# A change to a kernel

A Trainium2 kernel in raw Bass. Each change is traced through the code before it is run; then its result is given, and at the end why.

## The inputs

From the reference program:

~~~python
kernel_name = 'mk_flamingo_gated_d1_seqx_r2_9a48d0'
~~~

The reference program's inputs, by name, type and shape:

~~~text
x: float32 [16, 224, 512]
ctx_1024: float32 [16, 750, 512]
g_xattn: float32 [1]
g_ffn: float32 [1]
L0_ffn_gate_w: float32 [512, 8]
L0_ffn_w1: float32 [8, 512, 256]
L0_ffn_w2: float32 [8, 256, 512]
L0_ffn_w3: float32 [8, 512, 256]
~~~

## The kernel

This version passes the check below. Parts that the changes do not touch are left out, as marked.

~~~python
import concourse.bass as bass
from concourse import mybir
from contextlib import ExitStack
import numpy as np
F32 = mybir.dt.float32
F16 = mybir.dt.float16
I32 = mybir.dt.int32
U32 = mybir.dt.uint32
ALU = mybir.AluOpType
ACT = mybir.ActivationFunctionType
AX = mybir.AxisListType
B, S, D = 16, 224, 512
C = 750
E, HID, TOPK = 8, 256, 2
T = B * S
EPS = 1e-5
X_BITS = 10
TOP = 15
BIAS, MANT = 127, 23
HID_BITS = TOP - 2 * ((D - 1).bit_length() + TOP)
PARTS = ((0, 0), (0, 1), (1, 0))
A_BITS = -(D.bit_length() // 2)
ROOT = (BIAS + 1) // 2
P = 128
TT = S // 2
CR, NC = 125, 6
NQ = NC // 2
CS = CR + 1
KD = D // P
KH = HID // P
EB = T // P
TRASH = E * EB
NB = (T * TOPK) // P + E - 1
PEEL = 3
AHEAD = 2
NBM = NB + AHEAD
RING = 6
assert (NB - AHEAD - 1) % RING == 0
def hold(eng, sem, value):
    eng.wait_ge(sem, value)
    eng.nop(nofuse=True)
def later(i, n):
    return not isinstance(i, int) or i >= n
class Seq:
    def __init__(self, eng, sem, base=0):
        self.eng, self.sem, self.base, self.n = eng, sem, base, 0
    def done(self, ins):
        self.n += 1
        return ins.then_inc(self.sem, 1)
    def hold(self):
        hold(self.eng, self.sem, self.base + self.n)
    def settle(self):
        self.eng.wait_ge(self.sem, self.base + self.n)
def build(nc, x, ctx, g_xattn, g_ffn, gate_w, w1, w2, w3, out):
    xf_dram = nc.dram_tensor("xf_rows", (T + P, D), F32).ap()
    table = nc.dram_tensor("route_table", ((TRASH + 1) * P, 2), I32).ap()
    st = ExitStack()
    with st:
        def sb(name, shape, dt=F32):
            return st.enter_context(nc.sbuf_tensor(name, shape, dt))
        def ps(name, shape, dt=F32):
            return st.enter_context(nc.psum_tensor(name, shape, dt))
        def sem(name):
            return st.enter_context(nc.semaphore(name))
        w13 = sb("w13", [P, E * KD * 2 * 2 * HID], F16)
        w2s = sb("w2s", [P, E * KH * 2 * D], F16)
        w_raw = sb("w_raw", [P, KD * HID])
        w_sum = sb("w_sum", [P, 1])
        w_gsum = sb("w_gsum", [P, 1])
        w_exp = sb("w_exp", [P, 1], I32)
        w_expf = sb("w_expf", [P, 1])
        w_s = sb("w_s", [P, 1], I32)
        w_inv = sb("w_inv", [P, 3, E], I32)
        w1_s = sb("w1_s", [P, E])
        q_tmp = sb("q_tmp", [P, 2, E])
        Q = sb("Q", [P, E * 3])
        cols = [sb(f"cols{u}", [P, 3]) for u in range(2)]
        gate = sb("gate", [P, KD, E])
# ... lines 79 to 88 left out
        g_tanh = sb("g_tanh", [P, 2])
        ctx_raw = sb("ctx_raw", [P, NC, D])
        ctx_part = [[sb(f"ctx_part{u}{h}", [CR, NC, D], F16) for h in range(2)] for u in range(2)]
        ctxT_buf = [sb(f"ctxT{u}", [P, 2 * KD * NC * CS], F16) for u in range(2)]
        ctxT = [b[:, :].rearrange("p (g c) -> p g c", g=2 * KD) for b in ctxT_buf]
        ctx_sum = sb("ctx_sum", [P, 1])
        ctx_gsum = sb("ctx_gsum", [P, 1])
        ctx_exp = sb("ctx_exp", [P, 1], I32)
        ctx_expf = sb("ctx_expf", [P, 1])
        ctx_s = [sb(f"ctx_s{u}", [P, 1], I32) for u in range(2)]
        ctx_inv = sb("ctx_inv", [P, 1], I32)
        a_s = [sb(f"a_s{u}", [P, 1]) for u in range(2)]
        h_s = [sb(f"h_s{u}", [P, 1]) for u in range(2)]
        o_s = [sb(f"o_s{u}", [P, 1]) for u in range(2)]
        x_sb = [sb(f"x{u}", [TT, 2, D]) for u in range(2)]
        xn = sb("xn", [TT, 2, D])
        xnT = [sb(f"xnT{u}", [P, 2, KD, S], F16) for u in range(2)]
# ... lines 106 to 111 left out
        mv1 = sb("mv1", [TT, 2, 2])
# ... lines 113 to 120 left out
        M = sb("M", [TT, 2, E])
        R = sb("R", [TT, 2, E])
# ... lines 123 to 128 left out
        pos_f = sb("pos_f", [TT, 2 * TOPK])
        pos_i = [sb(f"pos_i{u}", [TT, 2 * TOPK], I32) for u in range(2)]
        route = [sb(f"route{u}", [TT, 2, TOPK, 2], I32) for u in range(2)]
        cnt_i = sb("cnt_i", [1, E], I32)
        nblk = sb("nblk", [1, E])
        first = sb("first", [1, E + 1])
        gap = sb("gap", [1, E])
        bidx = sb("bidx", [1, NBM])
        m_e = sb("m_e", [1, NBM])
        m_r = sb("m_r", [1, NBM])
        m_t = sb("m_t", [1, NBM])
        bmap = sb("bmap", [1, 2, NBM], I32)
        meta = [sb(f"meta{n}", [P, 2], I32) for n in range(RING)]
        score = [meta[n][:, 1:2].bitcast(F32) for n in range(RING)]
        words = [b[:, :].bitcast(I32) for b in ctxT_buf]
        init_i = words[1][:, 0:TRASH + 1]
# ... lines 145 to 159 left out
        dve_seq = sem("dve_seq")
        tanh_ready = sem("tanh_ready")
        table_ready = sem("table_ready")
        x_loaded = [sem(f"x_loaded{u}") for u in range(2)]
        ctx_loaded = [sem(f"ctx_loaded{q}") for q in range(NQ)]
        ctx_sum_ready, ctx_gsum_ready, ctx_scaled = (sem(n) for n in ("ctx_sum_ready", "ctx_gsum_ready", "ctx_scaled"))
        ctx_high, ctx_split = sem("ctx_high"), sem("ctx_split")
        a_high, a_split, xn_high = sem("a_high"), sem("a_split"), sem("xn_high")
        w_loaded, w_sum_ready, w_gsum_ready, w_scaled = (sem(n) for n in ("w_loaded", "w_sum_ready", "w_gsum_ready", "w_scaled"))
        w_high, w_split, q_ready, cols_ready = (sem(n) for n in ("w_high", "w_split", "q_ready", "cols_ready"))
        ctxT_made, ctxT_ready = sem("ctxT_made"), sem("ctxT_ready")
        h_made, a_ready, attn_part = sem("h_made"), sem("a_ready"), sem("attn_part")
        xn_ready = sem("xn_ready")
        small_made, small_ready = sem("small_made"), sem("small_ready")
        x2_ready, xf_ready = sem("x2_ready"), sem("xf_ready")
        mv1_ready, mv2_ready, rstd1_ready, rstd2_ready = (sem(n) for n in ("mv1_ready", "mv2_ready", "rstd1_ready", "rstd2_ready"))
# ... lines 176 to 188 left out
        hhT_made, hhT_ready = sem("hhT_made"), sem("hhT_ready")
        y_made, y_ready = sem("y_made"), sem("y_ready")
        added = sem("added")
        def batches(eng, body, seq=None, steps=0):
            for i in range(PEEL):
                body(i, i % 2, i // 2)
            pairs = (B - 1 - PEEL) // 2
            with eng.Fori(0, pairs) as it:
                if seq:
                    total, seq.base, seq.n = seq.base + seq.n, it * steps + (seq.base + seq.n), 0
                body(it * 2 + PEEL, PEEL % 2, it + PEEL // 2)
                body(it * 2 + (PEEL + 1), (PEEL + 1) % 2, it + (PEEL + 1) // 2)
                if seq:
                    assert seq.n == steps, seq.n
            if seq:
                seq.base, seq.n = total + pairs * steps, 0
            body(B - 1, (B - 1) % 2, (B - 1) // 2)
        def weight_at(kind, e, part):
            if kind == 2:
                return w2s[:, bass.ds(e * (KH * 2 * D), KH * 2 * D)].rearrange("p (k h n) -> p k h n", k=KH, h=2)[:, :, part, :]
            return w13[:, bass.ds(e * (KD * 4 * HID), KD * 4 * HID)].rearrange("p (k h n) -> p k h n", k=KD, h=2)[:, :, part, kind * HID:(kind + 1) * HID]
        def first_matrix(body, i, u, h):
            if not later(i, 1):
                body(0, 2, E - 1)
            elif u:
                body(h * 3 + 1, 0, h)
            else:
                body(h * 3, 2, h - 1)
        def second_matrix(body, i, u, h):
            if u:
                body(h * 3 + 2, 1, h)
# ... lines 220 to 227 left out
        def _(sp):
            def load_x(i, u):
                sp.dma_start(x_sb[u][:, :, :], x[bass.ds(i * S, S), :].rearrange("(t p) d -> p t d", p=TT)).then_inc(x_loaded[u], 16)
            def load_ctx(i, q):
                sp.dma_start(ctx_raw[0:CR, 2 * q:2 * q + 2, :],
                             ctx[bass.ds(i * C + 2 * q * CR, 2 * CR), :].rearrange("(c p) d -> p c d", p=CR)).then_inc(ctx_loaded[q], 16)
# ... lines 234 to 256 left out
            def store_norm(j):
                sp.wait_ge(xf_ready, j * 2 + 2)
                sp.dma_start(xf_dram[bass.ds(j * S, S), :].rearrange("(t p) d -> p t d", p=TT), xf[:, :, :]).then_inc(xf_stored, 16)
            def step(i, u, h, load_two=True):
                last = isinstance(i, int) and i == B - 1
                if later(i, 1):
                    store_rows(i - 1)
                    if not last:
                        load_x(i + 1, 1 - u)
                    store_norm(i - 1)
                if load_two:
                    for q in range(NQ - 1):
                        sp.wait_ge(ctx_split, i * NQ + (NQ + q + 1))
                        load_ctx(i + 2, q)
                second_matrix(load_weight, i, u, h)
                if load_two:
                    sp.wait_ge(ctx_split, i * NQ + 2 * NQ)
                    load_ctx(i + 2, NQ - 1)
                if not last:
                    first_matrix(load_weight, i + 1, 1 - u, h + u)
            for i in range(PEEL):
                step(i, i % 2, i // 2)
# ... lines 279 to 305 left out
        def _(pool):
# ... lines 307 to 326 left out
            seq.done(g.tensor_copy(ident16[:, :], ident[:, :]))
            def inv_std(mv, at, ready, out_ready, n):
                hold(pool, ready, n)
                seq.done(g.tensor_scalar(ve[:, at:at + 2], mv[:, :, 1], EPS, None, ALU.add))
                seq.hold()
                g.tensor_tensor(rstd[:, at:at + 2], ve[:, at:at + 2], neg_half[:, at:at + 2], ALU.pow).then_inc(out_ready, 1)
            def max_over_partitions(dst, src, ready, out_ready, n):
                hold(pool, ready, n)
                g.partition_all_reduce(dst, src, P, bass.bass_isa.ReduceOp.max).then_inc(out_ready, 1)
            def weight_sum(n, kind, e):
                max_over_partitions(w_gsum[:, :], w_sum[:, :], w_sum_ready, w_gsum_ready, n + 1)
            def exps(j):
                hold(pool, dl_ready, j + 1)
                g.tensor_tensor(ex[:, :, :].rearrange("p t e -> p (t e)"), euler[:, :], dl[:, :, :].rearrange("p t e -> p (t e)"), ALU.pow).then_inc(ex_ready, 1)
            def send_routes(j, v):
                hold(pool, route_ready, j + 1)
                for t in range(2):
                    for k in range(TOPK):
                        m = t * TOPK + k
                        g.indirect_dma_start(out=table, out_offset=bass.IndirectOffsetOnAxis(ap=pos_i[v][:, m:m + 1], axis=0),
                                             in_=route[v][:, t, k, :], in_offset=None).then_inc(routed[v], 16)
            max_over_partitions(ctx_gsum[:, :], ctx_sum[:, :], ctx_sum_ready, ctx_gsum_ready, 1)
            inv_std(mv1, 0, mv1_ready, rstd1_ready, 1)
            pool.wait_ge(table_ready, 48)
            def step(i, u, h):
                last = isinstance(i, int) and i == B - 1
                if not last:
                    max_over_partitions(ctx_gsum[:, :], ctx_sum[:, :], ctx_sum_ready, ctx_gsum_ready, i + 2)
                if later(i, 1):
                    inv_std(mv2, 2, mv2_ready, rstd2_ready, i)
                first_matrix(weight_sum, i, u, h)
                if later(i, 2):
                    exps(i - 2)
                if not last:
                    inv_std(mv1, 0, mv1_ready, rstd1_ready, i + 2)
                second_matrix(weight_sum, i, u, h)
                if later(i, 2):
                    send_routes(i - 2, u)
            batches(pool, step, seq, 4)
            inv_std(mv2, 2, mv2_ready, rstd2_ready, B)
            for j in (B - 2, B - 1):
                exps(j)
                send_routes(j, j % 2)
            pool.wait_ge(phase2, 1)
            for v in range(2):
                pool.wait_ge(routed[v], 16 * 2 * TOPK * B // 2)
# ... lines 373 to 391 left out
            for u in range(2):
                pool.wait_ge(gathered[u], 16 * ((NBM + 1 - u) // 2))
            pool.wait_ge(added, 16 * NB)
        @block.scalar
        def _(act):
            a = nc.scalar
            act.wait_ge(small_loaded, 48)
            a.activation(g_tanh[:, :], g_raw[:, :], ACT.Tanh).then_inc(tanh_ready, 1)
            def ctx_squares(i, u):
                for q in range(NQ):
                    hold(act, ctx_loaded[q], i * 16 + 16)
                if later(i, 2):
                    hold(act, attn_part, i * NQ - NQ)
                a.activation(ctx_part[u][0][:, :, :], ctx_raw[0:CR, :, :], ACT.Square, accum_out=ctx_sum[0:CR, :]).then_inc(ctx_sum_ready, 1)
            def weight_squares(n, kind, e):
                hold(act, w_loaded, n * 16 + 16)
                a.activation(weight_at(kind, e, 0), w_raw[:, :].rearrange("p (k n) -> p k n", k=(KD, KD, KH)[kind]), ACT.Square,
                             accum_out=w_sum[:, :]).then_inc(w_sum_ready, 1)
            def ctx_high_part(i, u, q):
                if q == 0:
                    hold(act, ctx_scaled, i + 1)
                    hold(act, ctx_sum_ready, i + 1)
                c = slice(2 * q, 2 * q + 2)
                a.activation(ctx_part[u][0][:, c, :], ctx_raw[0:CR, c, :], ACT.Copy, scale=ctx_s[u][0:CR, :].bitcast(F32)).then_inc(ctx_high, 1)
            def ctxT_out(i, u, c):
                act.wait_ge(ctxT_made, i * NC + c + 1)
                a.activation(ctxT[u][:, :, c * CS:c * CS + CR], T_half[c % 2], ACT.Copy).then_inc(ctxT_ready, 1)
            def gelu(i, u, q):
                n, m = i * NQ + q, (u + q) % 2
                act.wait_ge(h_made, n + 1)
                if later(i, 1) or q == 2:
                    act.wait_ge(a_split, n - 1)
                a.activation(a_f[m][:, :], H_ps[m][0:CR, 0:2 * S], ACT.Gelu_apprx_tanh, scale=h_s[u][0:CR, :]).then_inc(a_ready, 1)
                act.wait_ge(a_ready, n + 1)
                if later(i, 1):
                    act.wait_ge(attn_part, n + 1 - NQ)
                a.activation(a_part[0][:, 2 * q:2 * q + 2, :].rearrange("p c s -> p (c s)"), a_f[m][:, :], ACT.Copy, scale=a_s[u][0:CR, :]).then_inc(a_high, 1)
            def xfT_out(idx, t):
                act.wait_ge(small_made, idx + 1)
                a.activation(xfT[:, t, :, :], X_ps[:, 0:KD * TT].rearrange("p (k r) -> p k r", k=KD), ACT.Copy).then_inc(small_ready, 1)
            def xnT_high(idx, u, t):
                act.wait_ge(small_made, idx + 1)
                a.activation(xnT[u][:, 0, :, t * TT:(t + 1) * TT], X_ps[:, 0:KD * TT].rearrange("p (k r) -> p k r", k=KD), ACT.Copy, scale=2.0 ** X_BITS).then_inc(xn_high, 1)
            def weight_high(n, kind, e):
                hold(act, w_scaled, n + 1)
                hold(act, w_sum_ready, n + 1)
                a.activation(weight_at(kind, e, 0), w_raw[:, :].rearrange("p (k n) -> p k n", k=(KD, KD, KH)[kind]), ACT.Copy, scale=w_s[:, :].bitcast(F32)).then_inc(w_high, 1)
            act.wait_ge(pool_seq, POOL_START)
            ctx_squares(0, 0)
            for q in range(NQ):
                ctx_high_part(0, 0, q)
            for c in range(NC):
                ctxT_out(0, 0, c)
            for t in range(2):
                xnT_high(t, 0, t)
            act.wait_ge(table_ready, 48)
            def step(i, u, h):
                last = isinstance(i, int) and i == B - 1
                if not last:
                    ctx_squares(i + 1, 1 - u)
                first_matrix(weight_squares, i, u, h)
                gelu(i, u, 0)
                gelu(i, u, 1)
                if not last:
                    ctx_high_part(i + 1, 1 - u, 0)
                gelu(i, u, 2)
                if not last:
                    ctx_high_part(i + 1, 1 - u, 1)
                if later(i, 1):
                    for t in range(2):
                        xfT_out(i * 4 + t, t)
                first_matrix(weight_high, i, u, h)
                if not last:
                    for c in range(2):
                        ctxT_out(i + 1, 1 - u, c)
                    ctx_high_part(i + 1, 1 - u, 2)
                    for t in range(2):
                        xnT_high(i * 4 + 2 + t, 1 - u, t)
                second_matrix(weight_squares, i, u, h)
                if not last:
                    for c in range(2, NC):
                        ctxT_out(i + 1, 1 - u, c)
                second_matrix(weight_high, i, u, h)
            batches(act, step)
            for t in range(2):
                xfT_out((B - 1) * 4 + 2 + t, t)
            def rows_high(b, u):
                act.wait_ge(xgT_made, b + 1)
                a.activation(xgT[u][0], T_ps[u][:, :], ACT.Copy, scale=2.0 ** X_BITS).then_inc(xgT_high, 1)
            def hid_high(b):
                act.wait_ge(hhT_made, b + 1)
# ... lines 483 to 505 left out
        def _(dve):
# ... lines 507 to 512 left out
            def norm_stats(src, mv, ready):
# ... lines 514 to 516 left out
                for t in range(2):
                    last = v.bn_aggr(mv[:, t, :], stats[:, t, :])
                    if t == 0:
                        seq.done(last)
                last.then_inc(ready, 1)
            def scale_from(gmax, exp, expf, inv, s):
                seq.done(v.tensor_scalar(exp, gmax.bitcast(I32), MANT + 1, None, ALU.logical_shift_right))
                seq.settle()
                seq.done(v.tensor_scalar(expf, exp, float(ROOT), float(1 << MANT), ALU.add, ALU.mult))
                seq.settle()
                seq.done(v.tensor_scalar(inv, expf, float((TOP - 1) << MANT), None, ALU.subtract))
                return v.tensor_scalar(s, expf, -1.0, float((2 * BIAS + TOP - 1) << MANT), ALU.mult, ALU.add)
            def context_scale(i, u):
                dve.wait_ge(ctx_gsum_ready, i + 1)
                seq.done(scale_from(ctx_gsum[:, :], ctx_exp[:, :], ctx_expf[:, :], ctx_inv[:, :], ctx_s[u][:, :]))
                seq.settle()
                inv = ctx_inv[:, :].bitcast(F32)
                seq.done(v.tensor_scalar(a_s[u][:, :], ctx_s[u][:, :].bitcast(F32), 2.0 ** A_BITS, None, ALU.mult))
                seq.done(v.tensor_scalar(o_s[u][:, :], inv, inv, g_tanh[:, 0:1], ALU.mult, ALU.mult))
                seq.settle()
                seq.done(v.tensor_scalar(o_s[u][:, :], o_s[u][:, :], 2.0 ** -A_BITS, None, ALU.mult))
                seq.settle()
                v.tensor_scalar(h_s[u][:, :], inv, 2.0 ** -X_BITS, None, ALU.mult).then_inc(ctx_scaled, 1)
            def context_low(i, u, q):
                dve.wait_ge(ctx_high, i * NQ + q + 1)
                c = slice(2 * q, 2 * q + 2)
                v.scalar_tensor_tensor(ctx_part[u][1][:, c, :], ctx_raw[0:CR, c, :], ctx_s[u][0:CR, :].bitcast(F32), ctx_part[u][0][:, c, :],
                                       ALU.mult, ALU.subtract).then_inc(ctx_split, 1)
            def a_low(i, u, q):
                m = (u + q) % 2
                dve.wait_ge(a_high, i * NQ + q + 1)
                c = slice(2 * q, 2 * q + 2)
                high, low = (a_part[h][:, c, :].rearrange("p c s -> p (c s)") for h in range(2))
                v.scalar_tensor_tensor(low, a_f[m][:, :], a_s[u][0:CR, :], high, ALU.mult, ALU.subtract).then_inc(a_split, 1)
            def stats1(i, u, n_x):
                dve.wait_ge(x_loaded[u], n_x)
                norm_stats(x_sb[u], mv1, mv1_ready)
            def norm1(i, u):
                dve.wait_ge(mv1_ready, i + 1)
                dve.wait_ge(rstd1_ready, i + 1)
                if later(i, 1):
                    dve.wait_ge(small_made, i * 4 - 4 if later(i, 2) else 2)
                for t in range(2):
                    v.tensor_scalar(xn[:, t, :], x_sb[u][:, t, :], mv1[:, t, 0:1], rstd[:, t:t + 1], ALU.subtract, ALU.mult).then_inc(xn_ready, 1)
            def xnT_low(i, idx, u, t):
                dve.wait_ge(xn_high, i * 2 + t + 1)
                src = X_ps[:, 0:KD * TT].rearrange("p (k r) -> p k r", k=KD)
                high, low = (xnT[u][:, h, :, t * TT:(t + 1) * TT] for h in range(2))
                v.scalar_tensor_tensor(low, src, 2.0 ** X_BITS, high, ALU.mult, ALU.subtract).then_inc(small_ready, 1)
# ... lines 566 to 574 left out
            def norm2(j):
                dve.wait_ge(mv2_ready, j + 1)
                dve.wait_ge(rstd2_ready, j + 1)
                if later(j, 1):
                    dve.wait_ge(xf_stored, j * 16)
                    dve.wait_ge(small_made, j * 4 + 2)
                for t in range(2):
                    v.tensor_scalar(xf[:, t, :], x2[:, t, :], mv2[:, t, 0:1], rstd[:, 2 + t:3 + t], ALU.subtract, ALU.mult).then_inc(xf_ready, 1)
# ... lines 583 to 633 left out
                seq.done(v.reduce_sum(pos_f[:, :], pos_o[:, :, :, :].rearrange("p t k e -> p (t k) e"), AX.X))
                seq.settle()
                seq.done(v.tensor_copy(pos_i[u][:, :], pos_f[:, :]))
            def weight_scale(n, kind, e):
                dve.wait_ge(w_gsum_ready, n + 1)
                scale_from(w_gsum[:, :], w_exp[:, :], w_expf[:, :], w_inv[:, kind, bass.ds(e, 1)], w_s[:, :]).then_inc(w_scaled, 1)
                if kind == 0:
                    dve.wait_ge(w_scaled, n + 1)
                    seq.done(v.tensor_copy(w1_s[:, bass.ds(e, 1)], w_s[:, :].bitcast(F32)))
            def weight_low(n, kind, e):
                dve.wait_ge(w_high, n + 1)
                part = [weight_at(kind, e, h) for h in range(2)]
                v.scalar_tensor_tensor(part[1], w_raw[:, :].rearrange("p (k n) -> p k n", k=(KD, KD, KH)[kind]), w_s[:, :].bitcast(F32), part[0],
                                       ALU.mult, ALU.subtract).then_inc(w_split, 1)
            dve.wait_ge(tanh_ready, 1)
            stats1(0, 0, 16)
            context_scale(0, 0)
            context_low(0, 0, 0)
            norm1(0, 0)
            for q in range(1, NQ):
# ... lines 654 to 656 left out
            def step(i, u, h):
                last = isinstance(i, int) and i == B - 1
                j, w = i - 1, 1 - u
                if later(i, 1):
                    residual(j, w)
                    stats2(j)
                if later(i, 2):
                    route_top(i - 2)
                if not last:
                    context_scale(i + 1, w)
                first_matrix(weight_scale, i, u, h)
                a_low(i, u, 0)
                if later(i, 1):
                    norm2(j)
                a_low(i, u, 1)
                if not last:
                    stats1(i + 1, w, (h + u) * 16 + 16)
                    context_low(i + 1, w, 0)
                if later(i, 2):
                    route_pos(i - 2, u, h - 1)
                a_low(i, u, 2)
                if not last:
                    context_low(i + 1, w, 1)
                    norm1(i + 1, w)
                first_matrix(weight_low, i, u, h)
                if not last:
                    context_low(i + 1, w, 2)
                    for t in range(2):
                        xnT_low(i + 1, i * 4 + 2 + t, w, t)
                second_matrix(weight_scale, i, u, h)
                if later(i, 2):
                    route_scores(i - 2, u)
                second_matrix(weight_low, i, u, h)
# ... lines 690 to 719 left out
            seq.done(v.tensor_copy(bmap[:, 0, :], m_e[:, :]))
            one(v.tensor_scalar(bmap[:, 1, :], m_r[:, :], float(TRASH), None, ALU.add))
            v.engine_nop().then_inc(map_ready, 1)
            inv = w_inv[:, :, :].bitcast(F32)
            Qe = Q[:, :].rearrange("p (e c) -> p e c", c=3)
            seq.done(v.tensor_scalar(Qe[:, :, 0], inv[:, 0, :], 2.0 ** -X_BITS, None, ALU.mult))
            seq.done(v.tensor_scalar(Qe[:, :, 2], w1_s[:, :], 2.0 ** (HID_BITS - X_BITS), None, ALU.mult))
# ... lines 727 to 755 left out
        def _(pe):
            t_ = nc.tensor
            pe.wait_ge(pool_seq, POOL_START)
            def trans_ctx(i, u, c):
                n = i * NC + c
                pe.wait_ge(ctx_split, i * NQ + c // 2 + 1)
                if later(i, 1) or c >= 2:
                    pe.wait_ge(ctxT_ready, n - 1)
                for h in range(2):
                    for k in range(KD):
                        ins = t_.transpose(T_half[c % 2][:, h * KD + k, :], ctx_part[u][h][:, c, k * P:(k + 1) * P], ident16[0:CR, 0:CR])
                ins.then_inc(ctxT_made, 1)
# ... lines 768 to 785 left out
            def attend(i, u, q):
                pe.wait_ge(a_split, i * NQ + q + 1)
                if q == 0 and later(i, 1):
                    pe.wait_ge(x2_ready, i * 2)
                for c in (2 * q, 2 * q + 1):
                    for t in range(2):
                        for ha, hc in PARTS:
                            ins = t_.matmul(O_ps[t][0:TT, :], a_part[ha][:, c, t * TT:(t + 1) * TT], ctx_part[u][hc][:, c, :],
                                            start=c == 0 and (ha, hc) == PARTS[0], stop=c == NC - 1 and (ha, hc) == PARTS[-1])
                ins.then_inc(attn_part, 1)
            def rows_norm2(j, idx, t):
                pe.wait_ge(xf_ready, j * 2 + t + 1)
                small_trans(idx, xf[:, t, :])
            def rows_norm1(i, idx, t):
                pe.wait_ge(xn_ready, i * 2 + t + 1)
                small_trans(idx, xn[:, t, :])
            def logits(j):
                pe.wait_ge(small_ready, 4 * B if isinstance(j, int) and j == B - 1 else j * 4 + 6)
                if later(j, 1):
                    pe.wait_ge(pos_read, j)
                for t in range(2):
                    for k in range(KD):
                        ins = t_.matmul(lg_ps[:, t * E:(t + 1) * E], xfT[:, t, k, :], gate[:, k, :], start=k == 0, stop=k == KD - 1)
                ins.then_inc(logits_made, 1)
            def rank(j):
                pe.wait_ge(mask_ready, j + 1)
                if later(j, 1):
                    pe.wait_ge(pos_read, j)
                t_.matmul(rk_ps, lower[:, :], M[:, :, :].rearrange("p t e -> p (t e)"), start=True, stop=False)
                t_.matmul(rk_ps, ones[:, 0:TT], R[:, :, :].rearrange("p t e -> p (t e)"), start=False, stop=True).then_inc(rank_made, 1)
# ... lines 816 to 819 left out
                rows_norm1(0, t, t)
            def step(i, u, h):
                last = isinstance(i, int) and i == B - 1
                scores(i, u, 0)
                scores(i, u, 1)
                attend(i, u, 0)
                if later(i, 2):
                    rank(i - 2)
                scores(i, u, 2)
                if later(i, 1):
                    rows_norm2(i - 1, i * 4, 0)
                attend(i, u, 1)
                if later(i, 1):
                    rows_norm2(i - 1, i * 4 + 1, 1)
                if not last:
                    for c in range(2):
                        trans_ctx(i + 1, 1 - u, c)
                if later(i, 1):
                    logits(i - 1)
                if not last:
                    rows_norm1(i + 1, i * 4 + 2, 0)
                attend(i, u, 2)
                if not last:
                    rows_norm1(i + 1, i * 4 + 3, 1)
                    for c in range(2, NC):
                        trans_ctx(i + 1, 1 - u, c)
            batches(pe, step)
            rank(B - 2)
            for t in range(2):
# ... lines 849 to 886 left out
            def expert(b):
                return pe.value_load(bmap[0:1, 0, bass.ds(b, 1)], min_val=0, max_val=E - 1)
# ... lines 889 to 902 left out
            blocks(pe, step2)
            trans_hid(NB - 1)
            down(NB - 1, (NB - 1) % 2, expert(NB - 1), False)
DVE_STEPS = 84
POOL_START = 17
_INS = ['x', 'ctx_1024', 'g_xattn', 'g_ffn', 'L0_ffn_gate_w', 'L0_ffn_w1', 'L0_ffn_w2', 'L0_ffn_w3']
def kernel(**inputs):
# ... lines 910 to 913 left out
    for name in _INS:
# ... lines 915 to 918 left out
        args.append(nc.dram_tensor(f"in_{name}", a.shape, mybir.dt.from_np(a.dtype), kind="ExternalInput").ap())
    args.append(nc.dram_tensor("out_rows", (T + P, D), F32, kind="ExternalOutput").ap())
# ... lines 921 to 924 left out
~~~

## The check

Each version is built for the chip and then run in the instruction-level simulator with its race detector on. The run must end, and the outputs must be finite and agree with the reference within bounds. A version can fail by a data race, a semaphore race, a deadlock, NaN or inf, wrong values, a read of memory that it has not written, or a refusal by the build. The simulator fills memory that was never written with NaN and refuses most reads of bytes that still belong to an earlier tile. The race detector takes semaphore waits and drains, with what follows from them, as order. Queue order serves between TensorE's matmuls and transposes, except in the row-tile case below; on another engine it does not order a compute instruction's write after an earlier compute instruction's read, whatever the distance. It also counts as data races, when nothing orders them, two engines on one PSUM bank and 32-partition quadrant, reads included; two matmuls from different row tiles of one tiling mode into one bank and quadrant; and two Pool instructions in which different Q7 cores both read or both write the same 16 partitions, the cores being counted from each operand's start partition. A wait on an engine's compute instruction covers its earlier compute instructions. Most reads of SBUF or PSUM bytes last written under another tensor's name are refused, padding included.

## Change 1, to the kernel above

~~~diff
--- before.py
+++ after.py
@@ -67,12 +67,10 @@
         w_raw = sb("w_raw", [P, KD * HID])
         w_sum = sb("w_sum", [P, 1])
         w_gsum = sb("w_gsum", [P, 1])
-        w_exp = sb("w_exp", [P, 1], I32)
-        w_expf = sb("w_expf", [P, 1])
         w_s = sb("w_s", [P, 1], I32)
         w_inv = sb("w_inv", [P, 3, E], I32)
         w1_s = sb("w1_s", [P, E])
-        q_tmp = sb("q_tmp", [P, 2, E])
+        q_tmp = w_raw[:, 0:2 * E].rearrange("p (n e) -> p n e", n=2)
         Q = sb("Q", [P, E * 3])
         cols = [sb(f"cols{u}", [P, 3]) for u in range(2)]
         gate = sb("gate", [P, KD, E])
@@ -91,15 +89,19 @@
         ctx_part = [[sb(f"ctx_part{u}{h}", [CR, NC, D], F16) for h in range(2)] for u in range(2)]
         ctxT_buf = [sb(f"ctxT{u}", [P, 2 * KD * NC * CS], F16) for u in range(2)]
         ctxT = [b[:, :].rearrange("p (g c) -> p g c", g=2 * KD) for b in ctxT_buf]
-        ctx_sum = sb("ctx_sum", [P, 1])
-        ctx_gsum = sb("ctx_gsum", [P, 1])
-        ctx_exp = sb("ctx_exp", [P, 1], I32)
-        ctx_expf = sb("ctx_expf", [P, 1])
+        squares = [sb(f"squares{n}", [P, KD * HID], F16) for n in range(2)]
+        ctx_sum = sb("ctx_sum", [P, NQ])
+        ctx_gsum = sb("ctx_gsum", [P, NQ])
+        ctx_max = sb("ctx_max", [P, 1])
+        exp_i = sb("exp_i", [P, 1], I32)
+        exp_f = sb("exp_f", [P, 1])
         ctx_s = [sb(f"ctx_s{u}", [P, 1], I32) for u in range(2)]
-        ctx_inv = sb("ctx_inv", [P, 1], I32)
-        a_s = [sb(f"a_s{u}", [P, 1]) for u in range(2)]
-        h_s = [sb(f"h_s{u}", [P, 1]) for u in range(2)]
-        o_s = [sb(f"o_s{u}", [P, 1]) for u in range(2)]
+        ctx_inv = [sb(f"ctx_inv{u}", [P, 1], I32) for u in range(2)]
+        tanh_a = sb("tanh_a", [P, 1])
+        factors = sb("factors", [P, 6])
+        a_s = [factors[:, u:u + 1] for u in range(2)]
+        h_s = [factors[:, 2 + u:3 + u] for u in range(2)]
+        o_s = [factors[:, 4 + u:5 + u] for u in range(2)]
         x_sb = [sb(f"x{u}", [TT, 2, D]) for u in range(2)]
         xn = sb("xn", [TT, 2, D])
         xnT = [sb(f"xnT{u}", [P, 2, KD, S], F16) for u in range(2)]
@@ -129,16 +131,13 @@
         pos_f = sb("pos_f", [TT, 2 * TOPK])
         pos_i = [sb(f"pos_i{u}", [TT, 2 * TOPK], I32) for u in range(2)]
         route = [sb(f"route{u}", [TT, 2, TOPK, 2], I32) for u in range(2)]
-        cnt_i = sb("cnt_i", [1, E], I32)
-        nblk = sb("nblk", [1, E])
-        first = sb("first", [1, E + 1])
-        gap = sb("gap", [1, E])
+        nblk, first, gap = (xn[0:1, 1, n * 16:n * 16 + w] for n, w in enumerate((E, E + 1, E)))
+        cnt_i = xn[0:1, 1, 48:48 + E].bitcast(I32)
         bidx = sb("bidx", [1, NBM])
-        m_e = sb("m_e", [1, NBM])
-        m_r = sb("m_r", [1, NBM])
-        m_t = sb("m_t", [1, NBM])
+        m_e, m_r, m_t = (xn[0:1, 0, n * NBM:(n + 1) * NBM] for n in range(3))
         bmap = sb("bmap", [1, 2, NBM], I32)
-        meta = [sb(f"meta{n}", [P, 2], I32) for n in range(RING)]
+        meta_all = sb("meta", [P, RING, 2], I32)
+        meta = [meta_all[:, n, :] for n in range(RING)]
         score = [meta[n][:, 1:2].bitcast(F32) for n in range(RING)]
         words = [b[:, :].bitcast(I32) for b in ctxT_buf]
         init_i = words[1][:, 0:TRASH + 1]
@@ -163,6 +162,7 @@
         x_loaded = [sem(f"x_loaded{u}") for u in range(2)]
         ctx_loaded = [sem(f"ctx_loaded{q}") for q in range(NQ)]
         ctx_sum_ready, ctx_gsum_ready, ctx_scaled = (sem(n) for n in ("ctx_sum_ready", "ctx_gsum_ready", "ctx_scaled"))
+        factors_ready, w1_kept = sem("factors_ready"), sem("w1_kept")
         ctx_high, ctx_split = sem("ctx_high"), sem("ctx_split")
         a_high, a_split, xn_high = sem("a_high"), sem("a_split"), sem("xn_high")
         w_loaded, w_sum_ready, w_gsum_ready, w_scaled = (sem(n) for n in ("w_loaded", "w_sum_ready", "w_gsum_ready", "w_scaled"))
@@ -263,15 +263,16 @@
                     store_rows(i - 1)
                     if not last:
                         load_x(i + 1, 1 - u)
-                    store_norm(i - 1)
                 if load_two:
                     for q in range(NQ - 1):
                         sp.wait_ge(ctx_split, i * NQ + (NQ + q + 1))
                         load_ctx(i + 2, q)
-                second_matrix(load_weight, i, u, h)
+                if later(i, 1):
+                    store_norm(i - 1)
                 if load_two:
                     sp.wait_ge(ctx_split, i * NQ + 2 * NQ)
                     load_ctx(i + 2, NQ - 1)
+                second_matrix(load_weight, i, u, h)
                 if not last:
                     first_matrix(load_weight, i + 1, 1 - u, h + u)
             for i in range(PEEL):
@@ -330,11 +331,28 @@
                 seq.done(g.tensor_scalar(ve[:, at:at + 2], mv[:, :, 1], EPS, None, ALU.add))
                 seq.hold()
                 g.tensor_tensor(rstd[:, at:at + 2], ve[:, at:at + 2], neg_half[:, at:at + 2], ALU.pow).then_inc(out_ready, 1)
-            def max_over_partitions(dst, src, ready, out_ready, n):
-                hold(pool, ready, n)
-                g.partition_all_reduce(dst, src, P, bass.bass_isa.ReduceOp.max).then_inc(out_ready, 1)
-            def weight_sum(n, kind, e):
-                max_over_partitions(w_gsum[:, :], w_sum[:, :], w_sum_ready, w_gsum_ready, n + 1)
+            def scale_from(gmax, inv, s):
+                seq.done(g.tensor_scalar(exp_i[:, :], gmax.bitcast(I32), 0.5 ** (MANT + 1), None, ALU.mult))
+                seq.hold()
+                seq.done(g.tensor_scalar(exp_f[:, :], exp_i[:, :], float(ROOT), float(1 << MANT), ALU.add, ALU.mult))
+                seq.hold()
+                seq.done(g.tensor_scalar(inv, exp_f[:, :], float((TOP - 1) << MANT), None, ALU.subtract))
+                return g.tensor_scalar(s, exp_f[:, :], -1.0, float((2 * BIAS + TOP - 1) << MANT), ALU.mult, ALU.add)
+            def context_scale(i, u):
+                hold(pool, ctx_sum_ready, i * NQ + NQ)
+                g.partition_all_reduce(ctx_gsum[:, :], ctx_sum[:, :], P, bass.bass_isa.ReduceOp.max).then_inc(ctx_gsum_ready, 1)
+                hold(pool, ctx_gsum_ready, i + 1)
+                seq.done(g.tensor_scalar(ctx_max[:, :], ctx_gsum[:, 0:1], ctx_gsum[:, 1:2], ctx_gsum[:, 2:3], ALU.max, ALU.max))
+                seq.hold()
+                scale_from(ctx_max[:, :], ctx_inv[u][:, :], ctx_s[u][:, :]).then_inc(ctx_scaled, 1)
+            def weight_scale(n, kind, e):
+                hold(pool, w_sum_ready, n + 1)
+                g.partition_all_reduce(w_gsum[:, :], w_sum[:, :], P, bass.bass_isa.ReduceOp.max).then_inc(w_gsum_ready, 1)
+                hold(pool, w_gsum_ready, n + 1)
+                scale_from(w_gsum[:, :], w_inv[:, kind, bass.ds(e, 1)], w_s[:, :]).then_inc(w_scaled, 1)
+                if kind == 0:
+                    hold(pool, w_scaled, n + 1)
+                    g.tensor_copy(w1_s[:, bass.ds(e, 1)], w_s[:, :].bitcast(F32)).then_inc(w1_kept, 1)
             def exps(j):
                 hold(pool, dl_ready, j + 1)
                 g.tensor_tensor(ex[:, :, :].rearrange("p t e -> p (t e)"), euler[:, :], dl[:, :, :].rearrange("p t e -> p (t e)"), ALU.pow).then_inc(ex_ready, 1)
@@ -345,24 +363,25 @@
                         m = t * TOPK + k
                         g.indirect_dma_start(out=table, out_offset=bass.IndirectOffsetOnAxis(ap=pos_i[v][:, m:m + 1], axis=0),
                                              in_=route[v][:, t, k, :], in_offset=None).then_inc(routed[v], 16)
-            max_over_partitions(ctx_gsum[:, :], ctx_sum[:, :], ctx_sum_ready, ctx_gsum_ready, 1)
+            context_scale(0, 0)
             inv_std(mv1, 0, mv1_ready, rstd1_ready, 1)
             pool.wait_ge(table_ready, 48)
+            context_scale(1, 1)
             def step(i, u, h):
                 last = isinstance(i, int) and i == B - 1
-                if not last:
-                    max_over_partitions(ctx_gsum[:, :], ctx_sum[:, :], ctx_sum_ready, ctx_gsum_ready, i + 2)
                 if later(i, 1):
                     inv_std(mv2, 2, mv2_ready, rstd2_ready, i)
-                first_matrix(weight_sum, i, u, h)
+                first_matrix(weight_scale, i, u, h)
+                if not last:
+                    inv_std(mv1, 0, mv1_ready, rstd1_ready, i + 2)
                 if later(i, 2):
                     exps(i - 2)
-                if not last:
-                    inv_std(mv1, 0, mv1_ready, rstd1_ready, i + 2)
-                second_matrix(weight_sum, i, u, h)
+                if not isinstance(i, int) or i + 2 < B:
+                    context_scale(i + 2, u)
+                second_matrix(weight_scale, i, u, h)
                 if later(i, 2):
                     send_routes(i - 2, u)
-            batches(pool, step, seq, 4)
+            batches(pool, step, seq, POOL_STEPS)
             inv_std(mv2, 2, mv2_ready, rstd2_ready, B)
             for j in (B - 2, B - 1):
                 exps(j)
@@ -397,20 +416,22 @@
             a = nc.scalar
             act.wait_ge(small_loaded, 48)
             a.activation(g_tanh[:, :], g_raw[:, :], ACT.Tanh).then_inc(tanh_ready, 1)
-            def ctx_squares(i, u):
-                for q in range(NQ):
-                    hold(act, ctx_loaded[q], i * 16 + 16)
-                if later(i, 2):
-                    hold(act, attn_part, i * NQ - NQ)
-                a.activation(ctx_part[u][0][:, :, :], ctx_raw[0:CR, :, :], ACT.Square, accum_out=ctx_sum[0:CR, :]).then_inc(ctx_sum_ready, 1)
+            def ctx_squares(i, q):
+                act.wait_ge(ctx_loaded[q], i * 16 + 16)
+                if later(i, 1) or q:
+                    act.wait_ge(ctx_sum_ready, i * NQ + q)
+                a.activation(squares[0][0:CR, :].rearrange("p (c d) -> p c d", c=2), ctx_raw[0:CR, 2 * q:2 * q + 2, :], ACT.Square,
+                             accum_out=ctx_sum[0:CR, q:q + 1]).then_inc(ctx_sum_ready, 1)
             def weight_squares(n, kind, e):
-                hold(act, w_loaded, n * 16 + 16)
-                a.activation(weight_at(kind, e, 0), w_raw[:, :].rearrange("p (k n) -> p k n", k=(KD, KD, KH)[kind]), ACT.Square,
-                             accum_out=w_sum[:, :]).then_inc(w_sum_ready, 1)
+                act.wait_ge(w_loaded, n * 16 + 16)
+                if later(n, 1):
+                    act.wait_ge(w_sum_ready, n)
+                a.activation(squares[1][:, :], w_raw[:, :], ACT.Square, accum_out=w_sum[:, :]).then_inc(w_sum_ready, 1)
             def ctx_high_part(i, u, q):
                 if q == 0:
-                    hold(act, ctx_scaled, i + 1)
-                    hold(act, ctx_sum_ready, i + 1)
+                    act.wait_ge(ctx_scaled, i + 1)
+                    if later(i, 2):
+                        act.wait_ge(attn_part, i * NQ - NQ)
                 c = slice(2 * q, 2 * q + 2)
                 a.activation(ctx_part[u][0][:, c, :], ctx_raw[0:CR, c, :], ACT.Copy, scale=ctx_s[u][0:CR, :].bitcast(F32)).then_inc(ctx_high, 1)
             def ctxT_out(i, u, c):
@@ -419,6 +440,8 @@
             def gelu(i, u, q):
                 n, m = i * NQ + q, (u + q) % 2
                 act.wait_ge(h_made, n + 1)
+                if q == 0:
+                    act.wait_ge(factors_ready, i + 1)
                 if later(i, 1) or q == 2:
                     act.wait_ge(a_split, n - 1)
                 a.activation(a_f[m][:, :], H_ps[m][0:CR, 0:2 * S], ACT.Gelu_apprx_tanh, scale=h_s[u][0:CR, :]).then_inc(a_ready, 1)
@@ -434,10 +457,10 @@
                 a.activation(xnT[u][:, 0, :, t * TT:(t + 1) * TT], X_ps[:, 0:KD * TT].rearrange("p (k r) -> p k r", k=KD), ACT.Copy, scale=2.0 ** X_BITS).then_inc(xn_high, 1)
             def weight_high(n, kind, e):
                 hold(act, w_scaled, n + 1)
-                hold(act, w_sum_ready, n + 1)
                 a.activation(weight_at(kind, e, 0), w_raw[:, :].rearrange("p (k n) -> p k n", k=(KD, KD, KH)[kind]), ACT.Copy, scale=w_s[:, :].bitcast(F32)).then_inc(w_high, 1)
             act.wait_ge(pool_seq, POOL_START)
-            ctx_squares(0, 0)
+            for q in range(NQ):
+                ctx_squares(0, q)
             for q in range(NQ):
                 ctx_high_part(0, 0, q)
             for c in range(NC):
@@ -445,32 +468,43 @@
             for t in range(2):
                 xnT_high(t, 0, t)
             act.wait_ge(table_ready, 48)
+            for q in range(NQ):
+                ctx_squares(1, q)
             def step(i, u, h):
                 last = isinstance(i, int) and i == B - 1
-                if not last:
-                    ctx_squares(i + 1, 1 - u)
+                w = 1 - u
+                if not last:
+                    ctx_high_part(i + 1, w, 0)
+                gelu(i, u, 0)
+                if not last:
+                    ctx_high_part(i + 1, w, 1)
+                gelu(i, u, 1)
                 first_matrix(weight_squares, i, u, h)
-                gelu(i, u, 0)
-                gelu(i, u, 1)
-                if not last:
-                    ctx_high_part(i + 1, 1 - u, 0)
+                if not last:
+                    ctx_high_part(i + 1, w, 2)
+                    ctxT_out(i + 1, w, 0)
+                    ctxT_out(i + 1, w, 1)
+                if later(i, 1):
+                    xfT_out(i * 4, 0)
                 gelu(i, u, 2)
-                if not last:
-                    ctx_high_part(i + 1, 1 - u, 1)
-                if later(i, 1):
-                    for t in range(2):
-                        xfT_out(i * 4 + t, t)
                 first_matrix(weight_high, i, u, h)
-                if not last:
-                    for c in range(2):
-                        ctxT_out(i + 1, 1 - u, c)
-                    ctx_high_part(i + 1, 1 - u, 2)
-                    for t in range(2):
-                        xnT_high(i * 4 + 2 + t, 1 - u, t)
+                if later(i, 1):
+                    xfT_out(i * 4 + 1, 1)
+                if not last:
+                    ctxT_out(i + 1, w, 2)
+                    if not isinstance(i, int) or i + 2 < B:
+                        ctx_squares(i + 2, 0)
+                    ctxT_out(i + 1, w, 3)
+                    if not isinstance(i, int) or i + 2 < B:
+                        ctx_squares(i + 2, 1)
                 second_matrix(weight_squares, i, u, h)
                 if not last:
-                    for c in range(2, NC):
-                        ctxT_out(i + 1, 1 - u, c)
+                    if not isinstance(i, int) or i + 2 < B:
+                        ctx_squares(i + 2, 2)
+                    xnT_high(i * 4 + 2, w, 0)
+                    ctxT_out(i + 1, w, 4)
+                    xnT_high(i * 4 + 3, w, 1)
+                    ctxT_out(i + 1, w, 5)
                 second_matrix(weight_high, i, u, h)
             batches(act, step)
             for t in range(2):
@@ -519,24 +553,12 @@
                     if t == 0:
                         seq.done(last)
                 last.then_inc(ready, 1)
-            def scale_from(gmax, exp, expf, inv, s):
-                seq.done(v.tensor_scalar(exp, gmax.bitcast(I32), MANT + 1, None, ALU.logical_shift_right))
-                seq.settle()
-                seq.done(v.tensor_scalar(expf, exp, float(ROOT), float(1 << MANT), ALU.add, ALU.mult))
-                seq.settle()
-                seq.done(v.tensor_scalar(inv, expf, float((TOP - 1) << MANT), None, ALU.subtract))
-                return v.tensor_scalar(s, expf, -1.0, float((2 * BIAS + TOP - 1) << MANT), ALU.mult, ALU.add)
-            def context_scale(i, u):
-                dve.wait_ge(ctx_gsum_ready, i + 1)
-                seq.done(scale_from(ctx_gsum[:, :], ctx_exp[:, :], ctx_expf[:, :], ctx_inv[:, :], ctx_s[u][:, :]))
-                seq.settle()
-                inv = ctx_inv[:, :].bitcast(F32)
-                seq.done(v.tensor_scalar(a_s[u][:, :], ctx_s[u][:, :].bitcast(F32), 2.0 ** A_BITS, None, ALU.mult))
-                seq.done(v.tensor_scalar(o_s[u][:, :], inv, inv, g_tanh[:, 0:1], ALU.mult, ALU.mult))
-                seq.settle()
-                seq.done(v.tensor_scalar(o_s[u][:, :], o_s[u][:, :], 2.0 ** -A_BITS, None, ALU.mult))
-                seq.settle()
-                v.tensor_scalar(h_s[u][:, :], inv, 2.0 ** -X_BITS, None, ALU.mult).then_inc(ctx_scaled, 1)
+            def context_factors(i, u):
+                dve.wait_ge(ctx_scaled, i + 1)
+                s, inv = ctx_s[u][:, :].bitcast(F32), ctx_inv[u][:, :].bitcast(F32)
+                seq.done(v.tensor_scalar(a_s[u][:, :], s, 2.0 ** A_BITS, None, ALU.mult))
+                seq.done(v.tensor_scalar(o_s[u][:, :], inv, inv, tanh_a[:, :], ALU.mult, ALU.mult))
+                v.tensor_scalar(h_s[u][:, :], inv, 2.0 ** -X_BITS, None, ALU.mult).then_inc(factors_ready, 1)
             def context_low(i, u, q):
                 dve.wait_ge(ctx_high, i * NQ + q + 1)
                 c = slice(2 * q, 2 * q + 2)
@@ -634,20 +656,16 @@
                 seq.done(v.reduce_sum(pos_f[:, :], pos_o[:, :, :, :].rearrange("p t k e -> p (t k) e"), AX.X))
                 seq.settle()
                 seq.done(v.tensor_copy(pos_i[u][:, :], pos_f[:, :]))
-            def weight_scale(n, kind, e):
-                dve.wait_ge(w_gsum_ready, n + 1)
-                scale_from(w_gsum[:, :], w_exp[:, :], w_expf[:, :], w_inv[:, kind, bass.ds(e, 1)], w_s[:, :]).then_inc(w_scaled, 1)
-                if kind == 0:
-                    dve.wait_ge(w_scaled, n + 1)
-                    seq.done(v.tensor_copy(w1_s[:, bass.ds(e, 1)], w_s[:, :].bitcast(F32)))
             def weight_low(n, kind, e):
                 dve.wait_ge(w_high, n + 1)
                 part = [weight_at(kind, e, h) for h in range(2)]
                 v.scalar_tensor_tensor(part[1], w_raw[:, :].rearrange("p (k n) -> p k n", k=(KD, KD, KH)[kind]), w_s[:, :].bitcast(F32), part[0],
                                        ALU.mult, ALU.subtract).then_inc(w_split, 1)
             dve.wait_ge(tanh_ready, 1)
+            seq.done(v.tensor_scalar(tanh_a[:, :], g_tanh[:, 0:1], 2.0 ** -A_BITS, None, ALU.mult))
             stats1(0, 0, 16)
-            context_scale(0, 0)
+            seq.settle()
+            context_factors(0, 0)
             context_low(0, 0, 0)
             norm1(0, 0)
             for q in range(1, NQ):
@@ -659,31 +677,32 @@
                 j, w = i - 1, 1 - u
                 if later(i, 1):
                     residual(j, w)
+                if not last:
+                    context_factors(i + 1, w)
+                    context_low(i + 1, w, 0)
+                if later(i, 1):
                     stats2(j)
+                a_low(i, u, 0)
+                if not last:
+                    context_low(i + 1, w, 1)
+                a_low(i, u, 1)
+                if later(i, 1):
+                    norm2(j)
+                if not last:
+                    context_low(i + 1, w, 2)
+                    stats1(i + 1, w, (h + u) * 16 + 16)
                 if later(i, 2):
                     route_top(i - 2)
-                if not last:
-                    context_scale(i + 1, w)
-                first_matrix(weight_scale, i, u, h)
-                a_low(i, u, 0)
-                if later(i, 1):
-                    norm2(j)
-                a_low(i, u, 1)
-                if not last:
-                    stats1(i + 1, w, (h + u) * 16 + 16)
-                    context_low(i + 1, w, 0)
+                a_low(i, u, 2)
+                if not last:
+                    norm1(i + 1, w)
+                first_matrix(weight_low, i, u, h)
+                if not last:
+                    xnT_low(i + 1, i * 4 + 2, w, 0)
                 if later(i, 2):
                     route_pos(i - 2, u, h - 1)
-                a_low(i, u, 2)
-                if not last:
-                    context_low(i + 1, w, 1)
-                    norm1(i + 1, w)
-                first_matrix(weight_low, i, u, h)
-                if not last:
-                    context_low(i + 1, w, 2)
-                    for t in range(2):
-                        xnT_low(i + 1, i * 4 + 2 + t, w, t)
-                second_matrix(weight_scale, i, u, h)
+                if not last:
+                    xnT_low(i + 1, i * 4 + 3, w, 1)
                 if later(i, 2):
                     route_scores(i - 2, u)
                 second_matrix(weight_low, i, u, h)
@@ -720,6 +739,8 @@
             seq.done(v.tensor_copy(bmap[:, 0, :], m_e[:, :]))
             one(v.tensor_scalar(bmap[:, 1, :], m_r[:, :], float(TRASH), None, ALU.add))
             v.engine_nop().then_inc(map_ready, 1)
+            dve.wait_ge(w_scaled, 3 * E)
+            dve.wait_ge(w1_kept, E)
             inv = w_inv[:, :, :].bitcast(F32)
             Qe = Q[:, :].rearrange("p (e c) -> p e c", c=3)
             seq.done(v.tensor_scalar(Qe[:, :, 0], inv[:, 0, :], 2.0 ** -X_BITS, None, ALU.mult))
@@ -820,29 +841,33 @@
                 rows_norm1(0, t, t)
             def step(i, u, h):
                 last = isinstance(i, int) and i == B - 1
+                w = 1 - u
                 scores(i, u, 0)
                 scores(i, u, 1)
                 attend(i, u, 0)
+                if not last:
+                    trans_ctx(i + 1, w, 0)
+                    trans_ctx(i + 1, w, 1)
+                scores(i, u, 2)
+                if later(i, 1):
+                    rows_norm2(i - 1, i * 4, 0)
+                attend(i, u, 1)
+                if later(i, 1):
+                    rows_norm2(i - 1, i * 4 + 1, 1)
+                if not last:
+                    trans_ctx(i + 1, w, 2)
+                    trans_ctx(i + 1, w, 3)
                 if later(i, 2):
                     rank(i - 2)
-                scores(i, u, 2)
-                if later(i, 1):
-                    rows_norm2(i - 1, i * 4, 0)
-                attend(i, u, 1)
-                if later(i, 1):
-                    rows_norm2(i - 1, i * 4 + 1, 1)
-                if not last:
-                    for c in range(2):
-                        trans_ctx(i + 1, 1 - u, c)
-                if later(i, 1):
-                    logits(i - 1)
                 if not last:
                     rows_norm1(i + 1, i * 4 + 2, 0)
                 attend(i, u, 2)
                 if not last:
                     rows_norm1(i + 1, i * 4 + 3, 1)
-                    for c in range(2, NC):
-                        trans_ctx(i + 1, 1 - u, c)
+                    trans_ctx(i + 1, w, 4)
+                    trans_ctx(i + 1, w, 5)
+                if later(i, 1):
+                    logits(i - 1)
             batches(pe, step)
             rank(B - 2)
             for t in range(2):
@@ -903,7 +928,8 @@
             blocks(pe, step2)
             trans_hid(NB - 1)
             down(NB - 1, (NB - 1) % 2, expert(NB - 1), False)
-DVE_STEPS = 84
+DVE_STEPS = 64
+POOL_STEPS = 21
 POOL_START = 17
 _INS = ['x', 'ctx_1024', 'g_xattn', 'g_ffn', 'L0_ffn_gate_w', 'L0_ffn_w1', 'L0_ffn_w2', 'L0_ffn_w3']
 def kernel(**inputs):
~~~

### Trace

1. Hunks in order.
- `w_exp`, `w_expf` go; `q_tmp` becomes a view of `w_raw`.
- New `squares[0..1]` (2048 B each), `ctx_sum`/`ctx_gsum` widen to NQ=3, new `ctx_max`, `exp_i`, `exp_f`, `tanh_a`, `ctx_inv[u]`; `a_s`, `h_s`, `o_s` become columns of `factors`.
- `nblk`, `first`, `gap`, `cnt_i`, `m_*` become views of `xn`; `meta` is one tensor.
- Semaphores `factors_ready`, `w1_kept`.
- SP: `store_norm` and the second weight load move later.
- Pool: `scale_from`, `context_scale`, `weight_scale` arrive; `context_scale(i + 2, u)` in the step; `POOL_STEPS`.
- ACT: squares per q into scratch, two batches ahead; `attn_part` wait moves to `ctx_high_part`; `gelu` waits `factors_ready`; step reordered.
- DVE: `context_factors` replaces `context_scale`; step reordered; waits on `w_scaled`, `w1_kept` before `Q`.
- PE: transposes earlier, `rank` and `logits` later.
- `DVE_STEPS` 64, `POOL_STEPS` 21.

2. Step counts per pair of batches. Pool: `inv_std` 2×2 = 4, `context_scale` (1+3)×2 = 8, `weight_scale` 3×3 = 9, total 21. DVE loses 7×2 for `context_scale` and 3×3+1 for `weight_scale`, 24, and gains 2×2: 84−24+4 = 64. Both asserts hold.

3. Space. Printed large tensors: 65536+32768+4096+12288+24576+24192+8192+4096+7168 = 182912 B, plus 4096 B of `squares` = 187008 B against about 212992 B. `x2`, `xf`, `xfT`, `a_f`, `a_part` are declared in lines left out, so the total cannot be formed.

4. Pool operands. All are SBUF and start at partition 0. The two pointer scalars of `ctx_max` are both fp32. The shift becomes a multiply by 2^-24 into int32; rounding can raise the exponent by one, which halves `s` and doubles `inv` together. Whether Pool accepts max/max with two pointer scalars, the Trainium skill does not say. The initialisation of `ctx_sum` rows 125–127 is left out.

5. Pool against itself. `ctx_gsum` is read after `hold(pool, ctx_gsum_ready, i + 1)`. `exp_f` is rewritten only after a `seq.hold()` on the later `exp_i` write, which covers the previous `s` instruction and the `w1_s` copy. Closed.

6. `ctx_sum` rewrite. `ctx_squares(i + 2, 0)` follows `ctx_high_part(i + 1, w, 0)`, which waits `ctx_scaled` ≥ i+2, posted after the all-reduce of batch i+1. `squares[0]` is chained by `ctx_sum_ready` ≥ 3i+q; `squares[1]` and `w_sum` by `w_sum_ready` ≥ n and `weight_high`'s `w_scaled` hold.

7. `ctx_s[u]`, `ctx_inv[u]` rewrite for batch i+2. Pool waits `ctx_sum_ready` ≥ 3(i+2)+3. That square waits `ctx_loaded[2]`, whose load waits `ctx_split` ≥ 3i+6, i.e. `context_low(i + 1, w, 2)`. This covers DVE's earlier reads for batch i and, through `ctx_high`, ACT's. `ctx_part[u][0]` for batch i waits `attn_part` ≥ 3i−3, the end of `attend(i - 2, u, 2)`.

8. `factors`. DVE step i=1 (u=1, j=0, w=0) now runs `residual(0, 0)` and then directly `context_factors(2, 0)`, which writes `a_s[0]`, `o_s[0]`, `h_s[0]`.
- `h_s[0]`, `a_s[0]` readers on ACT, `gelu(0, 0, q)`: `a_low(0, 0, 2)` waited `a_high` ≥ 3. Ordered.
- `o_s[w]` holds batch j's factor, and no printed function on any engine reads it; `residual(j, w)` is the call that carries batch j with slot w. Its body and that of `stats2` are left out.
- Is the write `v.tensor_scalar(o_s[u][:, :], inv, inv, tanh_a...)` ordered after that read? Its only wait is `dve.wait_ge(ctx_scaled, i + 1)`, value 3 here. Pool posts 3 in its step 0, behind `ctx_squares(2, 2)` in ACT step 0, which depends on nothing from DVE step 1. So the wait says nothing about `residual(0, 0)`.
- Before the change, `stats2(j)` stood between the two, and `context_scale` had three `seq.settle()` calls on its own later DVE instructions ahead of the `o_s` write, each covering every earlier DVE instruction. All three were removed with that block, and `stats2` moved behind `context_factors`.
- `context_factors` has `seq.done` but no settle. Queue order on DVE does not order a write after an earlier read under the check. The write of `o_s[0]` is unordered against the residual's read of batch 0's value, first at i=1, and again in every step up to 14.

9. Progress through a middle step, i=5. ACT `ctx_high_part(6, w, 0)` needs `attn_part` ≥ 15, met in PE step 4. `xfT_out(20, 0)` needs `rows_norm2`, which needs `norm2(4)`; DVE reaches it after `a_low(5, u, 1)` and Pool's first `inv_std`. `norm2(4)` needs `xf_stored` ≥ 64, from `store_norm(3)` in SP step 4. The second `weight_squares` needs SP past `ctx_split` ≥ 21, given by `context_low(6, w, 2)`. `xnT_high(22)` needs PE past `rank(3)`, whose mask comes from DVE before `norm1`. `logits(4)` needs `small_ready` ≥ 22 and `pos_read` ≥ 4, from `route_pos(3)`. No cycle appears among the printed waits.

10. `xfT`: `logits(i - 1)` ends PE step i; the next `xfT_out` waits `small_made` from a later PE instruction, which covers it.

11. Last trips. `pairs = (16 − 1 − 3) // 2 = 6`; the loop runs i = 3…14 with i a register value. The guard `not isinstance(i, int) or i + 2 < B` is true for every loop trip, including i=14. ACT then calls `ctx_squares(16, 0)`, waiting `ctx_loaded[0]` ≥ 16·16+16 = 272. Sixteen batches give at most 16·16 = 256; a seventeenth `load_ctx` would index rows from 16·750, beyond the last batch. The SP loop that sets `load_two` is left out, but SP's diff adds no load. Pool's `context_scale(16, u)` likewise waits `ctx_sum_ready` ≥ 51 against 48 possible. ACT stops for good in step 14.

12. Views. `xn`, `w_raw` views stay under their own tensor's name; their writers are in the left-out phase after the batches, which is never reached. `w_scaled` ≥ 24 and `w1_kept` ≥ 8 match 24 matrices, 8 of kind 0. `tanh_a` is written, then `seq.settle()`, then read.

13. Weighing. The version cannot finish: the wait for 272 at i=14 is certain on printed lines. Earlier in the run, at DVE step 1, the rewrite of `o_s[w]` directly follows `residual(j, w)` with every covering settle removed; the detector judges by waits, so this holds on every schedule unless the left-out `residual` ends in a wait on its own increment. A build refusal for space or a Pool operand is possible but not shown. The forecast is a data race on `factors` met first, with the deadlock at batch 14 behind it.

Verdict before the run: it fails with a data race (chance of passing: 2 in 100).

### Result

The version failed with a data race.

~~~text
RaceCondition: Single-core race (core 0)
WRITE(factors) without proper synchronization with prior op READ(factors) which is DVE instruction #37, but this WRITE is only synchronized with DVE instructions through #34.
Prior Instruction I-2117 : DVE TensorScalarPtr out=[dt.float32@x2_set+512:[[1024, 112], [1, 512]]] in=[dt.float32@bank5_set:[[512, 112], [1, 512]], dt.float32@factors_set+4:[[6, 112], [1, 1]], dt.float32@x0_set+512:[[1024, 112], [1, 512]]] op0=AluOpType.mult reverse0=False op1=AluOpType.add reverse1=False apply_transpose=False is_tensor_scalar_addr=False is_scalar_tensor_tensor=True is_tensor_tensor_scan=False negate_second_output=False  update:S[x2_ready]++1
Current Instruction I-2120 : DVE TensorScalarPtr out=[dt.float32@factors_set+4:[[6, 128], [1, 1]]] in=[dt.float32@ctx_inv0_set:[[1, 128], [1, 1]], dt.float32@ctx_inv0_set:[[1, 128], [1, 1]], dt.float32@tanh_a_set:[[1, 128], [1, 1]]] op0=AluOpType.mult reverse0=False op1=AluOpType.mult reverse1=False apply_transpose=False is_tensor_scalar_addr=False is_scalar_tensor_tensor=False is_tensor_tensor_scan=False negate_second_output=False  update:S[dve_seq]++1
~~~

## Trying a fix

Step 8 found it: READ #37 is `residual(0, 0)` with `factors+4`, i.e. `o_s[0]`; the WRITE, ordered through #34, is in `context_factors(2, 0)`. It must wait for `x2_ready` at twice the finished batches. Step 11's deadlock is mended by unrolling i=13 and 14.

~~~diff
--- before.py
+++ after.py
@@ -193,5 +193,5 @@
             for i in range(PEEL):
                 body(i, i % 2, i // 2)
-            pairs = (B - 1 - PEEL) // 2
+            pairs = (B - 1 - PEEL) // 2 - 1
             with eng.Fori(0, pairs) as it:
                 if seq:
@@ -203,5 +203,6 @@
             if seq:
                 seq.base, seq.n = total + pairs * steps, 0
-            body(B - 1, (B - 1) % 2, (B - 1) // 2)
+            for i in range(PEEL + 2 * pairs, B):
+                body(i, i % 2, i // 2)
         def weight_at(kind, e, part):
             if kind == 2:
@@ -555,4 +556,6 @@
                 last.then_inc(ready, 1)
             def context_factors(i, u):
+                if later(i, 2):
+                    dve.wait_ge(x2_ready, i * 2 - 2)
                 dve.wait_ge(ctx_scaled, i + 1)
                 s, inv = ctx_s[u][:, :].bitcast(F32), ctx_inv[u][:, :].bitcast(F32)
~~~

For `context_factors(2, 0)` the wait is 2, posted by the second read of `residual(0, 0)`; later values rise by two with the batches, so no cycle arises. Five loop pairs cover 3 to 12, and integer bodies 13 to 15 let `i + 2 < B` stop at batch 15. Step counts per pair stay 64 and 21. The main risk is another race in left-out bodies after the reordering, or a left-out line that relies on six pairs. Chance of passing: 66 in 100.

The patched version passed the check.

The run confirms that the `x2_ready` wait orders the rewrite of `o_s` and that the version ends; it was not run on a chip. It cures the race, since the residual itself posts the count, and keeps the change. The batch 14 repair lies in `batches`, so PE and DVE are unrolled too, though of these four engines only ACT and Pool work on batch `i + 2`; no run tested that hunk alone.

## Why change 1 failed

The check decides it: outside TensorE, queue order does not order a compute instruction's write after an earlier compute instruction's read on the same engine. Before the change three `seq.settle()` calls stood ahead of the first `o_s` write, two in `scale_from` and one after it, and covered the residual; they left DVE with that block.

A second rule comes from the code: a Python guard inside a register loop is settled once, for all trips, so a look-ahead of two that rests on such a guard needs batch 14 outside the loop.

Harm on a chip is unsettled: what the Trainium skill ("VectorE: DVE Perf Modes") measures is stale same-engine reads after writes.

The trace in hindsight. Step 8 decided the case, and it holds: it inferred the `o_s` read from the left-out `residual`, and the message confirms it. It passed over DVE's own read of `a_s` in `a_low`, which the message does not report. Step 9 rested on the left-out `route_top` and `route_pos`; the pass of the patched version agrees with its finding of no cycle. The deadlock of step 11 was never met in a run, because the race came first and the patched version no longer has it. The doubts of steps 3 and 4 on space and Pool operands are settled: the build accepted the version.

To carry over. When a block moves off an engine other than TensorE, list the self-waits that leave with it, and for each buffer still rewritten on that engine find a wait that covers its last reader on the same engine. When a prefetch distance grows, test the end guard against the trips of a register loop, where `isinstance(i, int)` is false.
